# A change to a kernel

A Trainium2 kernel in Tile for eight cores. Each change is traced through the code before it is run; then its result is given, and at the end why.

## The inputs

From the reference program:

~~~python
kernel_name = 'mk_adaln_d1_jaxref_r4_478657'
~~~

The reference program's inputs, by name, type and shape, before any split over the cores:

~~~text
L0_attn_x: bfloat16 [8, 1024, 256]
L0_attn_W_in: bfloat16 [256, 512]
L0_attn_b_in: bfloat16 [512]
L0_attn_conv_w: bfloat16 [256, 1, 4]
L0_attn_conv_b: bfloat16 [256]
L0_attn_W_bc: bfloat16 [256, 32]
L0_attn_b_bc: bfloat16 [32]
L0_attn_W_dt: bfloat16 [256, 256]
L0_attn_b_dt: bfloat16 [256]
L0_attn_A_log: bfloat16 [256, 16]
L0_attn_D: bfloat16 [256]
L0_attn_W_out: bfloat16 [256, 256]
L0_attn_b_out: bfloat16 [256]
L0_attn_ln_g: bfloat16 [256]
L0_attn_ln_b: bfloat16 [256]
L0_ffn_ln_g: bfloat16 [256]
L0_ffn_ln_b: bfloat16 [256]
L0_ffn_aw1: bfloat16 [256, 1024]
L0_ffn_ab1: bfloat16 [1024]
L0_ffn_aw2: bfloat16 [1024, 256]
L0_ffn_ab2: bfloat16 [256]
L0_ffn_gate_w: bfloat16 [256, 6]
L0_ffn_gate_b: bfloat16 [6]
L0_ffn_ew1: bfloat16 [6, 256, 512]
L0_ffn_eb1: bfloat16 [6, 512]
L0_ffn_ew2: bfloat16 [6, 512, 256]
L0_ffn_eb2: bfloat16 [6, 256]
L0_ffn_gens: bfloat16 [4, 256, 256]
L0_ffn_gc_w: bfloat16 [512, 1]
L0_ffn_gc_b: bfloat16 [1]
L0_c: bfloat16 [8, 256]
L0_wmod: bfloat16 [256, 1536]
~~~

## The kernel

This version passes the check below.

~~~python
import math
import concourse.bass as bass
import concourse.tile as tile
from concourse import masks, mybir
F32 = mybir.dt.float32
FH = mybir.dt.float16
FR = mybir.dt.float32r
BF = mybir.dt.bfloat16
A = mybir.AluOpType
AF = mybir.ActivationFunctionType
PSUM = bass.MemoryType.PSUM
CHUNKS = [256, 384, 256, 128]
LA = 2
GRP = 4
T = 1024
D = 256
E = 6
NS = 16
NG = 4
NQ = NS // NG
EPS = 1e-5
EXPM_SQ = 2
EXPM_Q = 6
def input_shard_spec():
    return {
        "L0_attn_x": (("core_a", "core_b", "hbm"), None, None),
        "L0_c": (("core_a", "core_b", "hbm"), None),
        "L0_ffn_gens": (("core_a", "core_b"), None, None),
    }
def kernel(tc, ins, outs):
    nc = tc.nc
    out = outs[0]
    I = {k[3:]: v for k, v in ins.items()}
    from contextlib import ExitStack
    with ExitStack() as es:
        const = es.enter_context(tc.tile_pool(name="const", bufs=1))
        work = es.enter_context(tc.tile_pool(name="work", bufs=1))
        ps = es.enter_context(tc.tile_pool(name="ps", bufs=1, space=PSUM))
        def ct(shape, dt, name):
            return const.tile(shape, dt, name=name)
        def row_bc(name, n, parts=128, eng=None):
            t = ct([parts, n], BF, "rb_" + name)
            src = I[name]
            ap = src[:] if len(src.shape) == 1 else src[:, :].rearrange("a b -> (a b)")
            (eng or nc.sync).dma_start(out=t[:], in_=ap[None, :].broadcast_to([parts, n]))
            return t
        def col(name, k, parts=128, eng=None):
            t = ct([parts, k], BF, "c_" + name)
            src = I[name]
            ap = src[:] if len(src.shape) == 1 else src[:, :].rearrange("a b -> (a b)")
            (eng or nc.sync).dma_start(out=t[:], in_=ap.rearrange("(k p) -> p k", p=parts))
            return t
        bounds = []
        t0 = 0
        for c in CHUNKS:
            bounds.append((t0, c))
            t0 += c
        assert t0 == T
        NC = len(CHUNKS)
        S = [dict() for _ in CHUNKS]
        nt0 = CHUNKS[0] // 128
        sched = es.enter_context(tc.manual_schedule(engines={mybir.EngineType.Activation, mybir.EngineType.DVE, mybir.EngineType.Pool}))
        xt = ct([128, 8, D], BF, "xt")
        xr = I["attn_x"][0, :, :].rearrange("(j p) d -> p j d", p=128)
        nc.sync.dma_start(out=xt[:, 0:nt0, :], in_=xr[:, 0:nt0, :])
        ccol = ct([128, 2], BF, "ccol")
        nc.sync.dma_start(out=ccol[:], in_=I["c"][0, :].rearrange("(k p) -> p k", p=128))
        w_in = work.tile([128, 2, 2 * D], BF, name="w_in", tag="h2", bufs=1)
        winr = I["attn_W_in"][:, :].rearrange("(k p) m -> p k m", p=128)
        nc.sync.dma_start(out=w_in[:, :, 0:D], in_=winr[:, :, 0:D])
        cwb = work.tile([128, D, 4], BF, name="cwb", tag="he", bufs=3)
        nc.sync.dma_start(
            out=cwb[:].rearrange("p c k -> p (c k)"),
            in_=I["attn_conv_w"][:, :, :].rearrange("c o k -> (c o k)")[None, :].broadcast_to([128, 4 * D]),
        )
        a_log = ct([128, 2, NS], BF, "a_log")
        nc.sync.dma_start(out=a_log[:], in_=I["attn_A_log"][:, :].rearrange("(k p) n -> p k n", p=128))
        wmod = work.tile([128, 2, 6 * D], BF, name="wmod", tag="ha", bufs=2)
        wmr = I["wmod"][:, :].rearrange("(k p) m -> p k m", p=128)
        nc.sync.dma_start(out=wmod[:, :, 0 : 2 * D], in_=wmr[:, :, 0 : 2 * D])
        cw5 = ct([5, D], BF, "cw5")
        cb5 = ct([5, D], BF, "cb5")
        nc.vector.memset(cw5[:], 0.0)
        nc.vector.memset(cb5[:], 0.0)
        with nc.allow_non_contiguous_dma(reason="tiny transposed conv taps"):
            nc.sync.dma_start(out=cw5[0:4, :], in_=I["attn_conv_w"][:, :, :].rearrange("c o k -> (o k) c"))
        nc.sync.dma_start(out=cb5[4:5, :], in_=I["attn_conv_b"][:][None, :])
        bin5 = row_bc("attn_b_in", 2 * D, parts=5)
        w_bc = ct([128, 2, 32], BF, "w_bc")
        nc.sync.dma_start(out=w_bc[:], in_=I["attn_W_bc"][:, :].rearrange("(k p) m -> p k m", p=128))
        b_bc = col("attn_b_bc", 1, parts=32)
        w_dt = ct([128, 2, D], BF, "w_dt")
        nc.sync.dma_start(out=w_dt[:], in_=I["attn_W_dt"][:, :].rearrange("(k p) m -> p k m", p=128))
        b_dt = col("attn_b_dt", 2)
        nc.sync.dma_start(out=xt[:, nt0:8, :], in_=xr[:, nt0:8, :])
        nc.sync.dma_start(out=w_in[:, :, D:], in_=winr[:, :, D:])
        d_col = col("attn_D", 2)
        gens = ct([128, 2, D], BF, "gens")
        epst = ct([128, 1], F32, "epst")
        nc.gpsimd.memset(epst[:], EPS)
        mhalf = ct([128, 1], F32, "mhalf")
        nc.gpsimd.memset(mhalf[:], -0.5)
        mone = ct([128, 1], F32, "mone")
        nc.gpsimd.memset(mone[:], -1.0)
        ebase = ct([128, 1], F32, "ebase")
        nc.gpsimd.memset(ebase[:], math.e)
        wz = work.tile([128, 512], BF, name="wz", tag="mT", bufs=1)
        nc.vector.memset(wz[:], 0.0)
        def warm(n):
            p = ps.tile([128, 512], F32, name="warm", tag="moe0", bufs=1)
            for i in range(n):
                nc.tensor.matmul(p[:], wz[:, 0:128], wz[:], start=True, stop=True)
        idf = ct([128, 128], F32, "idf")
        masks.make_identity(nc, idf[:])
        idb = ct([128, 128], BF, "idb")
        nc.gpsimd.tensor_copy(idb[:], idf[:])
        ones = ct([1, 512], BF, "ones")
        nc.gpsimd.memset(ones[:], 1.0)
        ind5 = ct([5, 516], BF, "ind5")
        nc.gpsimd.memset(ind5[:], 1.0)
        nc.gpsimd.affine_select(
            out=ind5[:], in_=ind5[:], compare_op=A.is_ge, fill=0.0, base=-3, pattern=[[1, 516]], channel_multiplier=1
        )
        n1T = ct([128, 2, 4 + T], BF, "n1T")
        nc.gpsimd.memset(n1T[:, :, 0:4], 0.0)
        hlast = ct([128, 2, NQ, NG], BF, "hlast")
        def mm(shape, dt=F32, name="mm", tag="mm"):
            return ps.tile(shape, dt, name=name, tag=tag, bufs=1 if tag.startswith("moe") else 2)
        def w_(shape, dt, name, bufs=1):
            return work.tile(shape, dt, name=name, tag=name, bufs=bufs)
        def rstd_of(mv, nt, name):
            rs = w_([128, nt], F32, "rs_" + name, 4 if name == "1" else 1)
            nc.gpsimd.tensor_tensor(rs[:], mv[:, :, 1], epst[:].broadcast_to([128, nt]), A.add)
            nc.gpsimd.tensor_tensor(rs[:], rs[:], mhalf[:].broadcast_to([128, nt]), A.pow)
            return rs
        def stats(src, nt, name):
            st = w_([128, nt, 6], F32, "st_" + name)
            mv = w_([128, nt, 2], F32, "mv_" + name, 4 if name == "1" else 1)
            for j in range(nt):
                nc.vector.bn_stats(st[:, j], src[j])
            for j in range(nt):
                nc.vector.bn_aggr(mv[:, j], st[:, j])
            return mv
        sc = ct([128, 2], BF, "sc")
        nc.scalar.activation(sc[:], ccol[:], AF.Silu)
        an = ct([128, 2, NS], F32, "an")
        nc.scalar.activation(an[:], a_log[:], AF.Exp)
        sil = ct([128, 1], BF, "sil")
        nc.scalar.activation(sil[:], sc[:, 0:1], AF.Silu)
        warm(11)
        modc = mm([128, 4], name="modc")
        for i in range(4):
            for k in range(2):
                nc.tensor.matmul(
                    modc[:, i : i + 1], wmod[:, k, i * 128 : (i + 1) * 128], sc[:, k : k + 1],
                    start=(k == 0), stop=(k == 1),
                )
        mc = ct([128, 4], F32, "mc")
        wk = work.tile([128, 4, 2, D], BF, name="wk", tag="wb", bufs=1)
        bias5 = ct([5, D], BF, "bias5")
        F0 = {}
        def front_ln(ci):
            t0, tn = bounds[ci]
            nt = tn // 128
            j0 = t0 // 128
            mv = stats([xt[:, j0 + j, :] for j in range(nt)], nt, "1")
            F0[ci] = (mv, rstd_of(mv, nt, "1"))
        def front_n1(ci):
            t0, tn = bounds[ci]
            nt = tn // 128
            j0 = t0 // 128
            mv, rs = F0[ci]
            n1 = w_([128, nt, D], BF, "n1")
            for j in range(nt):
                nc.vector.tensor_scalar(
                    n1[:, j], xt[:, j0 + j], mv[:, j, 0:1], rs[:, j : j + 1], A.subtract, A.mult
                )
            pt = mm([128, 2, tn], BF, name="ptr")
            for j in range(nt):
                for k in range(2):
                    nc.tensor.transpose(pt[:, k, j * 128 : (j + 1) * 128], n1[:, j, k * 128 : (k + 1) * 128], idb[:])
            F0[ci] = pt
        def front_h(ci):
            t0, tn = bounds[ci]
            pt = F0[ci]
            for k in range(2):
                nc.vector.tensor_scalar(
                    n1T[:, k, 4 + t0 : 4 + t0 + tn], pt[:, k], mc[:, 2 + k : 3 + k], mc[:, k : k + 1], A.mult, A.add
                )
        def front_conv_mm(ci, tags=(None, None)):
            t0, tn = bounds[ci]
            s = S[ci]
            s["pc"] = []
            for cti in range(2):
                if tags[cti] is None:
                    p = mm([128, tn], name="pconv")
                else:
                    p = ps.tile([128, tn], F32, name="pconv", tag=tags[cti], bufs=2 if tags[cti] == "hid" else 1)
                cs = slice(cti * 128, (cti + 1) * 128)
                for k in range(2):
                    for tap in range(4):
                        o = 4 + t0 - 3 + tap
                        nc.tensor.matmul(
                            p[:], wk[:, tap, k, cs], n1T[:, k, o : o + tn], start=(tap == 0 and k == 0), stop=False
                        )
                nc.tensor.matmul(p[:], bias5[:, cs], ind5[:, min(t0, 4) : min(t0, 4) + tn], start=False, stop=True)
                s["pc"].append(p)
        def front_silu(ci):
            t0, tn = bounds[ci]
            s = S[ci]
            xc = ct([128, 2, tn], BF, f"xc{ci}")
            for cti in range(2):
                nc.scalar.activation(xc[:, cti], s["pc"][cti][:], AF.Silu)
            s["xc"] = xc
        def front_bc(ci):
            t0, tn = bounds[ci]
            s = S[ci]
            p = mm([32, tn], name="pbc")
            for k in range(2):
                nc.tensor.matmul(p[:], w_bc[:, k], s["xc"][:, k], start=(k == 0), stop=(k == 1))
            s["pbc"] = p
        def front_bc2(ci):
            t0, tn = bounds[ci]
            s = S[ci]
            p = s["pbc"]
            bc = w_([32, tn], BF, "bc")
            nc.vector.tensor_scalar(bc[:], p[:], b_bc[:, 0:1], None, A.add)
            bcd = nc.dram_tensor(f"bcd{ci}", [32, tn], BF)
            nc.sync.dma_start(out=bcd[:, :], in_=bc[:])
            s["bcd"] = bcd
        def front_gate(ci):
            t0, tn = bounds[ci]
            s = S[ci]
            sg = ct([128, 2, tn], BF, f"sg{ci}")
            for cti in range(2):
                p = mm([128, tn], name="pgate")
                cs = slice(D + cti * 128, D + (cti + 1) * 128)
                nc.tensor.matmul(p[:], bin5[0:1, cs], ones[:, 0:tn], start=True, stop=False)
                for k in range(2):
                    nc.tensor.matmul(p[:], w_in[:, k, cs], n1T[:, k, 4 + t0 : 4 + t0 + tn], start=False, stop=(k == 1))
                nc.scalar.activation(sg[:, cti], p[:], AF.Silu)
            s["sg"] = sg
        def front_dt(ci):
            t0, tn = bounds[ci]
            s = S[ci]
            xc = s["xc"]
            dt_ = ct([128, 2, tn], F32, f"dt{ci}")
            for cti in range(2):
                p = mm([128, tn], name="pdt")
                for k in range(2):
                    nc.tensor.matmul(
                        p[:], w_dt[:, k, cti * 128 : (cti + 1) * 128], xc[:, k], start=(k == 0), stop=(k == 1)
                    )
                nc.scalar.activation(dt_[:, cti], p[:], AF.Softplus, bias=b_dt[:, cti : cti + 1])
            s["dt"] = dt_
        def front_u(ci, ueng):
            t0, tn = bounds[ci]
            s = S[ci]
            u = ct([128, 2, tn], BF, f"u{ci}")
            for cti in range(2):
                ueng.tensor_tensor(u[:, cti], s["dt"][:, cti], s["xc"][:, cti], A.mult)
            s["u"] = u
        U = [(ci, nq, cti) for ci in range(NC) for nq in range(NQ) for cti in range(2)]
        UD = [dict() for _ in U]
        NU = len(U)
        def bcload(gi):
            ci, nq, cti = U[gi]
            t0, tn = bounds[ci]
            b = w_([128, 2, NG, tn], BF, "BC", 3)
            for q in range(2):
                r0 = q * 16 + nq * NG
                nc.sync.dma_start(
                    out=b[:, q].rearrange("p n t -> p (n t)"),
                    in_=S[ci]["bcd"][r0 : r0 + NG, :]
                    .rearrange("n t -> (n t)")[None, :]
                    .broadcast_to([128, NG * tn]),
                )
            UD[gi]["BC"] = UD[gi + 1]["BC"] = b
        def exps(gi):
            ci, nq, cti = U[gi]
            t0, tn = bounds[ci]
            dA = w_([128, NG, tn + 2], FH, "dA", 2 * GRP)
            nc.vector.memset(dA[:, :, 0:2], 0.0)
            for n in range(NG):
                nn = nq * NG + n
                nc.scalar.activation(dA[:, n, 2:], S[ci]["dt"][:, cti], AF.Exp, scale=an[:, cti, nn : nn + 1])
            UD[gi]["dA"] = dA
        def ubmul(gi, eng, half=None):
            ci, nq, cti = U[gi]
            t0, tn = bounds[ci]
            BC = UD[gi]["BC"]
            if half in (None, 0):
                uB = w_([128, NG, tn + 2], BF, "uB", 4)
                UD[gi]["uB"] = uB
                if ci == 0:
                    nc.gpsimd.memset(uB[:, :, 0:2], 0.0)
                else:
                    nc.gpsimd.memset(uB[:, :, 0:1], 0.0)
                    nc.gpsimd.tensor_copy(uB[:, :, 1], hlast[:, cti, nq])
            uB = UD[gi]["uB"]
            ns = slice(0, NG) if half is None else slice(half * NG // 2, (half + 1) * NG // 2)
            nn = NG if half is None else NG // 2
            eng.tensor_tensor(
                uB[:, ns, 2:], BC[:, 0, ns], S[ci]["u"][:, cti][:, None, :].broadcast_to([128, nn, tn]), A.mult
            )
        def scan(gi):
            ci, nq, cti = U[gi]
            t0, tn = bounds[ci]
            h = w_([128, NG, tn + 2], BF, "h", 2)
            d = UD[gi]
            nc.vector.tensor_tensor_scan(
                h[:].rearrange("p n t -> p (n t)"),
                d["dA"][:].rearrange("p n t -> p (n t)"),
                d["uB"][:].rearrange("p n t -> p (n t)"),
                0.0,
                A.mult,
                A.add,
            )
            d["h"] = h
        def carry(gi):
            ci, nq, cti = U[gi]
            if ci + 1 < NC:
                nc.gpsimd.tensor_copy(hlast[:, cti, nq], UD[gi]["h"][:, :, CHUNKS[ci] + 1])
        def gmul(gi):
            d = UD[gi]
            nc.vector.tensor_tensor(d["uB"][:, :, 2:], d["h"][:, :, 2:], d["BC"][:, 1], A.mult)
        def ysum(gi):
            ci, nq, cti = U[gi]
            t0, tn = bounds[ci]
            s = S[ci]
            if nq == 0:
                p = ps.tile([128, tn], F32, name="py", tag="py", bufs=2)
                s.setdefault("py", []).append(p)
                nc.tensor.matmul(p[:], diagd[:, cti], s["xc"][:, cti], start=True, stop=False)
            p = s["py"][cti]
            for n in range(NG):
                nc.tensor.matmul(
                    p[:], idb[:], UD[gi]["uB"][:, n, 2:], start=False, stop=(nq == NQ - 1 and n == NG - 1)
                )
            UD[gi].clear()
        W = {}
        def late_loads():
            nc.sync.dma_start(out=gens[:], in_=I["ffn_gens"][0, :, :].rearrange("(k p) m -> p k m", p=128))
            nc.sync.dma_start(out=wmod[:, :, 2 * D :], in_=wmr[:, :, 2 * D :])
            W["w_out"] = ct([128, 2, D], BF, "w_out")
            nc.sync.dma_start(out=W["w_out"][:], in_=I["attn_W_out"][:, :].rearrange("(k p) m -> p k m", p=128))
            W["b_out"] = row_bc("attn_b_out", D, parts=1)
            W["alng"] = row_bc("attn_ln_g", D)
            W["alnb"] = row_bc("attn_ln_b", D)
            W["flng"] = col("ffn_ln_g", 2)
            W["flnb"] = col("ffn_ln_b", 2)
            W["gate_w"] = ct([128, 2, E], BF, "gate_w")
            nc.sync.dma_start(out=W["gate_w"][:], in_=I["ffn_gate_w"][:, :].rearrange("(k p) m -> p k m", p=128))
            W["gate_b"] = row_bc("ffn_gate_b", E, parts=1)
            W["ab1"] = col("ffn_ab1", 8)
            W["eb1"] = ct([128, 24], BF, "eb1")
            nc.sync.dma_start(out=W["eb1"][:], in_=I["ffn_eb1"][:, :].rearrange("e (k p) -> p (e k)", p=128))
            W["ab2"] = row_bc("ffn_ab2", D, parts=1)
            W["gcr"] = row_bc("ffn_gc_w", 2 * D)
            W["gcb"] = row_bc("ffn_gc_b", 1, parts=1)
            W["eb2"] = ct([E, D], BF, "eb2")
            nc.sync.dma_start(out=W["eb2"][:], in_=I["ffn_eb2"][:, :])
            W["aw2"] = ct([128, 8, D], BF, "aw2")
            nc.sync.dma_start(out=W["aw2"][:], in_=I["ffn_aw2"][:, :].rearrange("(k p) m -> p k m", p=128))
        def late_loads2():
            W["aw1"] = ct([128, 2, 4 * D], BF, "aw1")
            nc.sync.dma_start(out=W["aw1"][:], in_=I["ffn_aw1"][:, :].rearrange("(k p) m -> p k m", p=128))
            W["ew1"] = ct([128, E, 2, 512], BF, "ew1")
            W["ew2"] = ct([128, E, 4, D], BF, "ew2")
            for e in range(E):
                nc.sync.dma_start(
                    out=W["ew1"][:, e], in_=I["ffn_ew1"][e, :, :].rearrange("(k p) m -> p k m", p=128)
                )
        def late_loads3():
            for e in range(E):
                nc.sync.dma_start(
                    out=W["ew2"][:, e], in_=I["ffn_ew2"][e, :, :].rearrange("(k p) m -> p k m", p=128)
                )
        P = {}
        modr = ct([128, 6, D], BF, "modr")
        screp = ct([128, 2, 128], BF, "screp")
        def prep_mod(i):
            if i == 1:
                nc.vector.tensor_copy(screp[:], sc[:, :, None].broadcast_to([128, 2, 128]))
            p = mm([128, 512], name="modp")
            for k in range(2):
                nc.tensor.matmul(
                    p[:], screp[:, k], wmod[:, k, i * 512 : (i + 1) * 512], start=(k == 0), stop=(k == 1)
                )
            P[f"modp{i}"] = p
        def prep_mod2(i):
                p = P.pop(f"modp{i}")
                nc.scalar.copy(modr[:, 2 * i : 2 * i + 2, :].rearrange("p a b -> p (a b)"), p[:])
        def prep_tail():
            raw = modr[:, 2:6:3]
            gg = ct([128, 2, D], BF, "gg")
            sgn = work.tile([128, 2, D], BF, name="cl_s", tag="mT", bufs=1)
            nc.vector.tensor_scalar(sgn[:], raw, 0.0, 2.0, A.is_ge, A.mult)
            nc.vector.tensor_scalar(sgn[:], sgn[:], -1.0, None, A.add)
            nc.vector.tensor_tensor(gg[:], raw, sgn[:], A.mult)
            nc.vector.tensor_scalar(gg[:], gg[:], 0.25, None, A.max)
            nc.vector.tensor_tensor(gg[:], gg[:], sgn[:], A.mult)
            ga, gb = gg[:, 0], gg[:, 1]
            gag = ct([128, D], BF, "gag")
            gab = ct([128, D], BF, "gab")
            nc.gpsimd.tensor_tensor(gag[:], ga, W["alng"][:], A.mult)
            nc.gpsimd.tensor_tensor(gab[:], ga, W["alnb"][:], A.mult)
            cb1 = ct([128, D], BF, "cb1")
            nc.vector.tensor_scalar(cb1[:], modr[:, 4], 1.0, None, A.add)
            fl = ct([128, 4], F32, "fl")
            nc.vector.tensor_copy(fl[:, 0:2], W["flng"][:])
            nc.vector.tensor_copy(fl[:, 2:4], W["flnb"][:])
            P.update(gag=gag, gab=gab, cb1=cb1, gb=gb, fl=fl)
        def prep_z(part):
            if part == 0:
                P["vz"] = ct([128, 8], F32, "vz")
                P["junk"] = ct([128, D], BF, "junk")
            vz, junk = P["vz"], P["junk"]
            aw2, gcr = W["aw2"], W["gcr"]
            for m in range(4 * part, 4 * part + 4):
                nc.vector.tensor_tensor_reduce(
                    junk[:], aw2[:, m], gcr[:, 0:D], 1.0, 0.0, A.mult, A.add, vz[:, m : m + 1]
                )
            if part == 0:
                return
            vzb = ct([128, 8], BF, "vzb")
            nc.vector.tensor_copy(vzb[:], vz[:])
            zb = ct([1, 1], F32, "zb")
            nc.vector.tensor_tensor_reduce(junk[0:1, :], W["ab2"][:], gcr[0:1, 0:D], 1.0, 0.0, A.mult, A.add, zb[:])
            zbb = ct([1, 1], BF, "zbb")
            nc.vector.tensor_tensor(zbb[:], zb[:], W["gcb"][:], A.add)
            ab2g = ct([1, D], BF, "ab2g")
            nc.vector.tensor_tensor(ab2g[:], W["ab2"][:], P["gb"][0:1, :], A.mult)
            P.update(vzb=vzb, zbb=zbb, ab2g=ab2g)
        def prep_aw2(half):
            aw2 = W["aw2"]
            hs = slice(half * 2, half * 2 + 2)
            nc.gpsimd.tensor_tensor(aw2[:, hs], aw2[:, hs], P["gb"][:, None, :].broadcast_to([128, 2, D]), A.mult)
        def expm():
            exbuf = work.tile([128, 8, 2, D], FR, name="exbuf", tag="every", bufs=1)
            B, BT, B2T, X, XT, Xb, Y, cbuf = (exbuf[:, i] for i in range(8))
            sB = 1.0 / (1 << EXPM_SQ)
            cf = [1.0 / math.factorial(i) for i in range(2 * EXPM_Q)]
            idr = work.tile([128, 128], FR, name="idr", tag="tmp", bufs=2)
            nc.gpsimd.tensor_copy(idr[:], idf[:])
            cIs = [cbuf[:, i // 2, (i % 2) * 128 : (i % 2) * 128 + 128] for i in range(4)]
            cIs += [Y[:, 0, 0:128]]
            top = work.tile([128, 128], F32, name="etop", tag="tmp", bufs=2)
            nc.gpsimd.tensor_scalar(top[:], idf[:], cf[2 * EXPM_Q - 2], 1.0, A.mult, A.mult)
            for q in range(EXPM_Q - 1):
                nc.gpsimd.tensor_scalar(cIs[q], idf[:], cf[2 * q], 1.0, A.mult, A.mult)
            nc.vector.tensor_scalar(B, gens[:], sB, None, A.mult)
            def transp(src, ident):
                p = mm([128, 2, D], name="ptr32", tag="moe0")
                for i in range(2):
                    for k in range(2):
                        nc.tensor.matmul(
                            p[:, i, k * 128 : (k + 1) * 128], src[:, k, i * 128 : (i + 1) * 128], ident,
                            start=True, stop=True,
                        )
                return p
            def prod(lT, r, diag=None, tag="moe1"):
                p = mm([128, 2, D], name="pprod", tag=tag)
                for i in range(2):
                    for k in range(2):
                        nc.tensor.matmul(
                            p[:, i], lT[:, k, i * 128 : (i + 1) * 128], r[:, k], start=(k == 0),
                            stop=(k == 1 and diag is None),
                        )
                    if diag is not None:
                        nc.tensor.matmul(
                            p[:, i, i * 128 : (i + 1) * 128], idr[:], diag, start=False, stop=True
                        )
                return p
            p = transp(gens, idb[:])
            cT = cf[2 * EXPM_Q - 1] * sB
            nc.vector.tensor_scalar(X, gens[:], cT, None, A.mult)
            for i in range(2):
                bs = slice(i * 128, (i + 1) * 128)
                nc.vector.scalar_tensor_tensor(X[:, i, bs], gens[:, i, bs], cT, top[:], A.mult, A.add)
            yield
            nc.vector.tensor_scalar(BT, p[:], sB, None, A.mult)
            p = prod(B, BT)
            yield
            nc.vector.tensor_copy(B2T, p[:])
            other = Xb
            for q in range(EXPM_Q - 2, -1, -1):
                p = prod(B2T, X, diag=cIs[q])
                yield
                nc.vector.scalar_tensor_tensor(other, gens[:], cf[2 * q + 1] * sB, p[:], A.mult, A.add)
                X, other = other, X
            p = transp(X, idr[:])
            yield
            nc.vector.tensor_copy(XT, p[:])
            for sidx in range(EXPM_SQ):
                last = sidx == EXPM_SQ - 1
                if last:
                    send_ = ct([128, 2, 2 * D], BF, "esend")
                    Yn, YT = send_[:, 0, :].rearrange("p (k d) -> p k d", k=2), send_[:, 1, :].rearrange(
                        "p (k d) -> p k d", k=2
                    )
                else:
                    Yn, YT = Y, cbuf
                p = prod(XT, X)
                yield
                nc.vector.tensor_copy(Yn, p[:])
                p = prod(X, XT)
                yield
                nc.vector.tensor_copy(YT, p[:])
                X, XT = Yn, YT
            ev = work.tile([128, 8, 4 * D], BF, name="ev", tag="every", bufs=1)
            mine = send_[:].rearrange("p a b -> p (a b)")
            with tc.collective(replica_groups=[list(range(8))], shared_outs=[ev[:]], sems=1) as cc:
                (recv,) = cc.sems
                inc = cc.remote_dma_broadcast_einops(ev[:], mine, remote_sem=recv, repeat="R p f -> S p R f")
                cc.wait_inc(recv, inc, acquire=[ev[:]])
            yield
            yield
            yield
            def E_(i, tr):
                return ev[:, 2 * i, (2 * D if tr else 0) : (4 * D if tr else 2 * D)].rearrange(
                    "p (k d) -> p k d", k=2
                )
            V = E_(3, False)
            for i in (2, 1, 0):
                p = prod(E_(i, True), V, tag="mm")
                yield
                Vn = w_([128, 2, D], BF, "eV", 2)
                nc.vector.tensor_copy(Vn[:], p[:])
                V = Vn
            rz = ct([128, 2], F32, "rz")
            for k in range(2):
                nc.vector.tensor_tensor_reduce(
                    P["junk"][:], V[:, k], W["gcr"][:, D : 2 * D], 1.0, 0.0, A.mult, A.add, rz[:, k : k + 1]
                )
            rzb = ct([128, 2], BF, "rzb")
            nc.vector.tensor_copy(rzb[:], rz[:])
            rg = ct([128, 2, D], BF, "rg")
            nc.vector.tensor_tensor(rg[:], V[:], P["gb"][:, None, :].broadcast_to([128, 2, D]), A.mult)
            P.update(rzb=rzb, rg=rg)
        def ln_steps(ci):
            t0, tn = bounds[ci]
            nt = tn // 128
            j0 = t0 // 128
            s = S[ci]
            bcx = lambda r: r[:, None, :].broadcast_to([128, nt, D])
            xb = xt[:, j0 : j0 + nt]
            def l0():
                y2 = work.tile([128, 2, tn], BF, name="y2", tag="mT", bufs=1)
                for cti in range(2):
                    nc.vector.tensor_tensor(y2[:, cti], s["py"][cti][:], s["sg"][:, cti], A.mult)
                s["y2"] = y2
                nc.gpsimd.tensor_tensor(xb, xb, bcx(P["gab"]), A.add)
            def l1():
                y2 = s["y2"]
                s["pr"] = []
                for jp in range((nt + 1) // 2):
                    js = list(range(jp * 2, min(nt, jp * 2 + 2)))
                    pr = mm([128, 2, D], name="pr")
                    for jj, j in enumerate(js):
                        ts = slice(j * 128, (j + 1) * 128)
                        nc.tensor.matmul(pr[:, jj], ones[:, 0:128], W["b_out"][:], start=True, stop=False)
                        for k in range(2):
                            nc.tensor.matmul(pr[:, jj], y2[:, k, ts], W["w_out"][:, k], start=False, stop=False)
                        for k in range(2):
                            nc.tensor.matmul(
                                pr[:, jj, k * 128 : (k + 1) * 128],
                                n1T[:, k, 4 + t0 + j * 128 : 4 + t0 + (j + 1) * 128],
                                idb[:],
                                start=False,
                                stop=(k == 1),
                            )
                        s["pr"].append(pr[:, jj])
            def l2():
                s["mv2"] = stats(s["pr"], nt, "2")
                s["rs2"] = rstd_of(s["mv2"], nt, "2")
            def l3():
                n2 = w_([128, nt, D], BF, "n1")
                x1 = w_([128, nt, D], BF, "x1", 2)
                for j in range(nt):
                    nc.vector.scalar_tensor_tensor(
                        n2[:, j], s["pr"][j], s["mv2"][:, j, 0:1], P["gag"][:], A.subtract, A.mult
                    )
                for j in range(nt):
                    nc.vector.scalar_tensor_tensor(
                        x1[:, j], n2[:, j], s["rs2"][:, j : j + 1], xb[:, j], A.mult, A.add
                    )
                s["mv3"] = stats([x1[:, j] for j in range(nt)], nt, "3")
                s["rs3"] = rstd_of(s["mv3"], nt, "3")
                s["x1"] = x1
            def l4():
                x1 = s["x1"]
                h2 = w_([128, nt, D], BF, "h2")
                for j in range(nt):
                    nc.vector.tensor_scalar(
                        h2[:, j], x1[:, j], s["mv3"][:, j, 0:1], s["rs3"][:, j : j + 1], A.subtract, A.mult
                    )
                nc.vector.tensor_tensor(h2[:], h2[:], bcx(P["cb1"]), A.mult)
                nc.vector.tensor_tensor(h2[:], h2[:], bcx(modr[:, 3]), A.add)
                s["mv4"] = stats([h2[:, j] for j in range(nt)], nt, "4")
                s["rs4"] = rstd_of(s["mv4"], nt, "4")
                s["h2"] = h2
            def l5():
                h2, x1 = s["h2"], s["x1"]
                n4 = w_([128, nt, D], BF, "n1")
                for j in range(nt):
                    nc.vector.tensor_scalar(
                        n4[:, j], h2[:, j], s["mv4"][:, j, 0:1], s["rs4"][:, j : j + 1], A.subtract, A.mult
                    )
                pt = mm([128, 2, tn], BF, name="ptr4")
                for j in range(nt):
                    for k in range(2):
                        nc.tensor.transpose(
                            pt[:, k, j * 128 : (j + 1) * 128], n4[:, j, k * 128 : (k + 1) * 128], idb[:]
                        )
                s["pt"] = pt
            def l6():
                h2, x1 = s["h2"], s["x1"]
                n4T = w_([128, 2, tn], BF, "n4T", 2)
                fl = P["fl"]
                for k in range(2):
                    nc.vector.tensor_scalar(
                        n4T[:, k], s["pt"][:, k], fl[:, k : k + 1], fl[:, 2 + k : 3 + k], A.mult, A.add
                    )
                s.update(n4T=n4T, base=x1)
            def l7():
                h2, x1 = s["h2"], s["x1"]
                nc.gpsimd.tensor_tensor(h2[:], h2[:], bcx(P["gb"]), A.mult)
                nc.gpsimd.tensor_tensor(x1[:], h2[:], x1[:], A.add)
            return [l0, l1, l2, l3, l4, l5, l6, l7]
        def ffn_fns(ci):
            t0, tn = bounds[ci]
            nt = tn // 128
            s = S[ci]
            def logits():
                n4T = s["n4T"]
                pl = mm([128, nt, 8], name="pl")
                for j in range(nt):
                    nc.tensor.matmul(pl[:, j, 0:E], ones[:, 0:128], W["gate_b"][:], start=True, stop=False)
                    for k in range(2):
                        nc.tensor.matmul(
                            pl[:, j, 0:E], n4T[:, k, j * 128 : (j + 1) * 128], W["gate_w"][:, k], start=False,
                            stop=(k == 1),
                        )
                lg = w_([128, nt, 8], F32, "lg")
                nc.gpsimd.memset(lg[:], -1e30)
                s["pl"], s["lg"] = pl, lg
            def route1():
                lg, pl = s["lg"], s["pl"]
                nc.vector.tensor_copy(lg[:, :, 0:E], pl[:, :, 0:E])
                mx = w_([128, nt, 8], F32, "mx")
                for j in range(nt):
                    nc.vector.max(mx[:, j], lg[:, j])
                df = w_([128, nt, 4], F32, "df")
                ex_, e1, p1, th = (df[:, :, i] for i in range(4))
                bc1 = lambda c: c[:].broadcast_to([128, nt])
                g = nc.gpsimd
                g.tensor_tensor(e1, mx[:, :, 1], mx[:, :, 0], A.subtract)
                g.tensor_tensor(ex_, bc1(ebase), e1, A.pow)
                g.tensor_tensor(e1, ex_, bc1(mone), A.subtract)
                g.tensor_tensor(p1, e1, bc1(mone), A.pow)
                g.tensor_tensor(ex_, ex_, p1, A.mult)
                g.tensor_tensor(th, p1, ex_, A.subtract)
                w1 = w_([128, nt, E], F32, "w1")
                w2 = w_([128, nt, E], F32, "w2")
                b3 = lambda a: a[:, :, None].broadcast_to([128, nt, E])
                nc.vector.tensor_tensor(w1[:], lg[:, :, 0:E], b3(mx[:, :, 0]), A.is_ge)
                nc.vector.tensor_tensor(w2[:], lg[:, :, 0:E], b3(mx[:, :, 1]), A.is_ge)
                g.tensor_tensor(w1[:], w1[:], b3(th), A.mult)
                g.tensor_tensor(w2[:], w2[:], b3(ex_), A.mult)
                wtk = w_([128, nt, E], BF, "wtk")
                g.tensor_tensor(wtk[:], w1[:], w2[:], A.add)
                s["wtk"] = wtk
            def route2():
                wtk = s["wtk"]
                pw = mm([E, tn], BF, name="pw")
                for j in range(nt):
                    nc.tensor.transpose(pw[:, j * 128 : (j + 1) * 128], wtk[:, j], idb[:])
                s["pw"] = pw
            def route3():
                wT = w_([E, tn], BF, "wT", 2)
                nc.vector.tensor_copy(wT[:], s["pw"][:])
                wd = nc.dram_tensor(f"wd{ci}", [E, tn], BF)
                nc.sync.dma_start(out=wd[:, :], in_=wT[:])
                wb = w_([128, E, tn], BF, "wb")
                nc.sync.dma_start(
                    out=wb[:].rearrange("p n t -> p (n t)"),
                    in_=wd[:, :].rearrange("n t -> (n t)")[None, :].broadcast_to([128, E * tn]),
                )
                s.update(wT=wT, wb=wb)
            def abel(lo, hi):
                for m in range(lo, hi):
                    if m == 0:
                        s["ha"] = work.tile([128, 8, tn], BF, name="ha", tag="ha", bufs=2)
                    p = ps.tile([128, tn], F32, name="phid", tag="hid", bufs=2)
                    for k in range(2):
                        nc.tensor.matmul(
                            p[:], W["aw1"][:, k, m * 128 : (m + 1) * 128], s["n4T"][:, k], start=(k == 0),
                            stop=(k == 1),
                        )
                    nc.scalar.activation(s["ha"][:, m], p[:], AF.Gelu, bias=W["ab1"][:, m : m + 1])
            def hid(e):
                he = work.tile([128, 4, tn], BF, name="he", tag="he", bufs=3)
                s.setdefault("he", {})[e] = he
                for m in range(4):
                    p = ps.tile([128, tn], F32, name="phid", tag="hid", bufs=2)
                    for k in range(2):
                        nc.tensor.matmul(
                            p[:], W["ew1"][:, e, k, m * 128 : (m + 1) * 128], s["n4T"][:, k], start=(k == 0),
                            stop=(k == 1),
                        )
                    nc.scalar.activation(he[:, m], p[:], AF.Gelu, bias=W["eb1"][:, e * 4 + m : e * 4 + m + 1])
            def wmul(e, eng=None):
                he = s["he"][e]
                (eng or nc.vector).tensor_tensor(
                    he[:], he[:], s["wb"][:, e][:, None, :].broadcast_to([128, 4, tn]), A.mult
                )
            def second(e):
                he = s["he"][e]
                if e == 0:
                    s["pm"] = [ps.tile([128, tn], F32, name=f"pm{i}", tag=f"moe{i}", bufs=1) for i in range(2)]
                    for i in range(2):
                        nc.tensor.matmul(
                            s["pm"][i][:], W["eb2"][:, i * 128 : (i + 1) * 128], s["wT"][:], start=True, stop=False
                        )
                for m in range(4):
                    for i in range(2):
                        nc.tensor.matmul(
                            s["pm"][i][:], W["ew2"][:, e, m, i * 128 : (i + 1) * 128], he[:, m], start=False,
                            stop=(e == E - 1 and m == 3),
                        )
            def fin_m():
                mT = w_([128, 2, tn], BF, "mT")
                for i in range(2):
                    nc.scalar.copy(mT[:, i], s["pm"][i][:])
                s["mT"] = mT
                s["ot"] = w_([128, nt, D], BF, "ot", 2)
                s["tz"] = w_([128, nt, 3], F32, "tz", 2)
                s["pa"] = {}
            def fin_a(j):
                mT = s["mT"]
                ha = s["ha"]
                ts = slice(j * 128, (j + 1) * 128)
                pz = mm([128, 1], name="pz")
                nc.tensor.matmul(pz[:], ones[:, 0:128], P["zbb"][:], start=True, stop=False)
                pa = ps.tile([128, 2, D], F32, name="pa", tag="hid", bufs=2)
                nc.tensor.matmul(pa[:, 0], ones[:, 0:128], P["ab2g"][:], start=True, stop=False)
                for m in range(8):
                    nc.tensor.matmul(pa[:, 0], ha[:, m, ts], W["aw2"][:, m], start=False, stop=(m == 7))
                    nc.tensor.matmul(pz[:], ha[:, m, ts], P["vzb"][:, m : m + 1], start=False, stop=False)
                for k in range(2):
                    nc.tensor.matmul(pa[:, 1], mT[:, k, ts], P["rg"][:, k], start=(k == 0), stop=(k == 1))
                    nc.tensor.matmul(pz[:], mT[:, k, ts], P["rzb"][:, k : k + 1], start=False, stop=(k == 1))
                tz = s["tz"]
                nc.scalar.activation(tz[:, j, 0:1], pz[:], AF.Tanh, scale=0.5)
                s["pa"][j] = pa
            def fin_b(j):
                tz = s["tz"]
                pa = s["pa"][j]
                nc.vector.tensor_scalar(tz[:, j, 1:2], tz[:, j, 0:1], 0.5, 0.5, A.mult, A.add)
                nc.vector.tensor_scalar(tz[:, j, 2:3], tz[:, j, 0:1], -0.5, 0.5, A.mult, A.add)
                tmp = w_([128, D], BF, "tmp", 2)
                nc.scalar.activation(tmp[:], pa[:, 1], AF.Copy, scale=tz[:, j, 1:2])
                nc.gpsimd.tensor_tensor(tmp[:], tmp[:], s["base"][:, j], A.add)
                s["tmp"] = s.get("tmp", {})
                s["tmp"][j] = tmp
            def fin_c(j):
                nc.vector.scalar_tensor_tensor(
                    s["ot"][:, j], s["pa"][j][:, 0], s["tz"][:, j, 2:3], s["tmp"][j][:], A.mult, A.add
                )
            def send():
                every = w_([128, 8, nt * D], BF, "every")
                mine = s["ot"][:].rearrange("p a b -> p (a b)")
                with tc.collective(replica_groups=[list(range(8))], shared_outs=[every[:]], sems=1) as cc:
                    (recv,) = cc.sems
                    inc = cc.remote_dma_broadcast_einops(every[:], mine, remote_sem=recv, repeat="R p f -> S p R f")
                    cc.wait_inc(recv, inc, acquire=[every[:]])
                for r in range(8):
                    nc.sync.dma_start(
                        out=out[r, t0 : t0 + tn, :].rearrange("(j p) d -> p j d", p=128),
                        in_=every[:, r].rearrange("p (j d) -> p j d", j=nt),
                    )
            class Fns:
                pass
            f = Fns()
            f.logits, f.route1, f.route2, f.route3 = logits, route1, route2, route3
            f.abel, f.hid, f.wmul, f.second = abel, hid, wmul, second
            f.fin_m, f.fin_a, f.fin_b, f.fin_c, f.send, f.nt = fin_m, fin_a, fin_b, fin_c, send, nt
            return f
        diagd = ct([128, 2, 128], BF, "diagd")
        def wkmul(k, eng):
            eng.tensor_tensor(
                wk[:, :, k],
                w_in[:, k, 0:D][:, None, :].broadcast_to([128, 4, D]),
                cwb[:].rearrange("p c k -> p k c"),
                A.mult,
            )
        front_ln(0)
        front_n1(0)
        wkmul(0, nc.vector)
        wkmul(1, nc.gpsimd)
        nc.vector.tensor_copy(mc[:, 0:2], modc[:, 0:2])
        nc.vector.tensor_scalar(mc[:, 2:4], modc[:, 2:4], 1.0, None, A.add)
        warm(2)
        front_h(0)
        nc.vector.tensor_tensor(bias5[:], bin5[:, 0:D], cw5[:], A.mult)
        nc.vector.tensor_tensor(bias5[:], bias5[:], cb5[:], A.add)
        front_conv_mm(0)
        front_silu(0)
        nc.vector.tensor_scalar(an[:], an[:], -1.0, None, A.mult)
        for c in range(1, NC):
            front_ln(c)
        front_bc(0)
        front_bc2(0)
        bcload(0)
        bcload(2)
        front_dt(0)
        late_loads()
        front_n1(1)
        front_u(0, nc.vector)
        front_h(1)
        front_n1(2)
        front_h(2)
        front_conv_mm(1, ("hid", "hid"))
        for gi in range(2 * GRP):
            exps(gi)
        ubmul(0, nc.vector)
        ubmul(1, nc.gpsimd)
        BG = {}
        def at(slot, pos, *fns):
            BG.setdefault((slot, pos), []).extend(fns)
        at(0, 1, lambda: front_conv_mm(2, ("moe0", "moe1")), late_loads2)
        at(0, 1, lambda: front_n1(3))
        at(0, 2, lambda: front_h(3))
        for k in range(2):
            at(0, 2, lambda k=k: nc.gpsimd.tensor_tensor(
                diagd[:, k], idb[:], d_col[:, k : k + 1].broadcast_to([128, 128]), A.mult))
        at(2, 1, lambda: prep_mod(1), lambda: prep_mod2(1), lambda: prep_mod(2), lambda: prep_mod2(2))
        at(5, 1, prep_tail)
        at(2, 0, lambda: front_conv_mm(3), lambda: [front_silu(c) for c in range(1, NC)], late_loads3)
        at(3, 0, lambda: front_bc(1))
        at(3, 1, lambda: front_bc2(1), lambda: [front_gate(c) for c in range(2)])
        at(4, 0, lambda: [front_gate(c) for c in range(2, NC)])
        at(4, 1, lambda: [front_dt(c) for c in range(1, NC)])
        at(5, 0, lambda: front_bc(2))
        at(5, 2, lambda: front_u(1, nc.gpsimd))
        at(6, 0, lambda: front_bc2(2))
        at(6, 1, lambda: front_bc(3))
        at(7, 0, lambda: front_bc2(3))
        at(6, 1, lambda: prep_z(0))
        at(7, 1, lambda: prep_z(1))
        at(7, 2, lambda: front_u(2, nc.gpsimd), lambda: front_u(3, nc.gpsimd))
        for i in range(4):
            at(9 + i, 2, lambda i=i: prep_aw2(i))
        ex = expm()
        for i in range(25):
            at(3 + i, 1 if i < 17 else 0, lambda: next(ex, None))
        FN = [ffn_fns(ci) for ci in range(NC)]
        LS = [ln_steps(ci) for ci in range(NC)]
        def lane(ci):
            b = 8 * (ci + 1)
            f = FN[ci]
            L = LS[ci]
            q = lambda fn, *a: (lambda: fn(*a))
            at(b, 2, L[0], L[1])
            at(b + 1, 1, L[2])
            at(b + 2, 0, L[3])
            at(b + 2, 1, L[4])
            at(b + 3, 0, L[5])
            at(b + 3, 1, L[6], f.logits, q(f.abel, 0, 4))
            at(b + 3, 2, q(f.abel, 4, 8))
            at(b + 4, 0, f.route1)
            at(b + 4, 2, L[7])
            at(b + 5, 0, f.route2)
            at(b + 5, 1, f.route3)
            if ci + 2 < NC:
                at(b + 6, 1, q(f.hid, 0))
                at(b + 6, 2, q(f.hid, 1))
                at(b + 7, 0, q(f.hid, 2))
                at(b + 7, 1, q(f.wmul, 0), q(f.second, 0), q(f.hid, 3))
                at(b + 7, 2, q(f.wmul, 1), q(f.second, 1))
                at(b + 8, 0, q(f.wmul, 2, nc.gpsimd), q(f.second, 2))
                at(b + 9, 1, q(f.wmul, 3), q(f.second, 3))
                at(b + 10, 1, q(f.hid, 4))
                at(b + 10, 2, q(f.hid, 5))
                at(b + 11, 1, q(f.wmul, 4), q(f.second, 4))
                at(b + 12, 0, q(f.wmul, 5, nc.gpsimd), q(f.second, 5))
                at(b + 12, 2, f.fin_m)
                pos = [(b + 13 + (i + 2) // 3, (i + 2) % 3) for i in range(9)]
                for j in range(f.nt):
                    at(*pos[j], q(f.fin_a, j))
                    at(*pos[j + 1], q(f.fin_b, j))
                    at(*pos[j + 2], q(f.fin_c, j))
                at(b + 16, 0, f.send)
            else:
                at(b + 4, 2, q(f.hid, 0))
                at(b + 5, 1, q(f.hid, 1))
                at(b + 6, 1, q(f.hid, 2))
                at(b + 7, 1, q(f.wmul, 0), q(f.second, 0))
        for ci in range(NC - 1):
            lane(ci)
        expsched = {6: range(8, 12)}
        for gi in range(8, NU, 4):
            expsched[gi] = range(gi + 4, min(gi + 8, NU))
        def run(gi, pos):
            for f in BG.pop((gi, pos), []):
                f()
        for gi in range(NU):
            for k in expsched.get(gi, ()):
                exps(k)
            if gi > 0:
                carry(gi - 1)
                ysum(gi - 1)
            if gi + LA < NU:
                ubmul(gi + LA, nc.gpsimd, 0)
            run(gi, 0)
            if gi + LA < NU:
                ubmul(gi + LA, nc.gpsimd, 1)
            scan(gi)
            run(gi, 1)
            if gi + 4 < NU and gi % 2 == 0:
                bcload(gi + 4)
            gmul(gi)
            run(gi, 2)
        for key in sorted(BG):
            run(*key)
        f, L, p = FN[NC - 1], LS[NC - 1], FN[NC - 2]
        ysum(NU - 1)
        L[0]()
        L[1]()
        p.wmul(1)
        p.second(1)
        p.hid(3)
        L[2]()
        p.wmul(2)
        p.second(2)
        p.hid(4)
        L[3]()
        p.wmul(3)
        p.second(3)
        p.hid(5)
        L[4]()
        p.wmul(4)
        p.second(4)
        L[5]()
        p.wmul(5)
        p.second(5)
        p.fin_m()
        L[6]()
        f.logits()
        f.abel(0, 4)
        f.route1()
        p.fin_a(0)
        f.route2()
        f.abel(4, 8)
        p.fin_b(0)
        f.route3()
        p.fin_c(0)
        L[7]()
        for j in range(1, p.nt):
            p.fin_a(j)
            p.fin_b(j)
            p.fin_c(j)
        p.send()
        for e in range(E):
            f.hid(e)
            f.wmul(e)
            if e:
                f.second(e - 1)
        f.second(E - 1)
        f.fin_m()
        for j in range(f.nt):
            f.fin_a(j)
            f.fin_b(j)
            f.fin_c(j)
        f.send()
~~~

## The check

Each version is built for the chip and then run in the instruction-level simulator with its race detector on. The run must end, and the outputs must be finite and agree with the reference within bounds. A version can fail by a data race, a semaphore race, a deadlock, NaN or inf, wrong values, a read of memory that it has not written, or a refusal by the build. The simulator fills memory that was never written with NaN and refuses most reads of bytes that still belong to an earlier tile. Tile gives a tile its slot at its first write; tiles of one tag take their slots in the order in which the code first writes them, while other ready work may be reordered; a deadlock over slots is found when the kernel is built. The race detector takes semaphore waits and drains, with what follows from them, as order. Queue order serves between TensorE's matmuls and transposes, except in the row-tile case below; on another engine it does not order a compute instruction's write after an earlier compute instruction's read, whatever the distance. It also counts as data races, when nothing orders them, two engines on one PSUM bank and 32-partition quadrant, reads included; two matmuls from different row tiles of one tiling mode into one bank and quadrant; and two Pool instructions in which different Q7 cores both read or both write the same 16 partitions, the cores being counted from each operand's start partition. A wait on an engine's compute instruction covers its earlier compute instructions. Most reads of SBUF or PSUM bytes last written under another tensor's name are refused, padding included.

## Change 1, to the kernel above

~~~diff
--- before.py
+++ after.py
@@ -516,7 +516,6 @@
                 cc.wait_inc(recv, inc, acquire=[ev[:]])
             yield
             yield
-            yield
             def E_(i, tr):
                 return ev[:, 2 * i, (2 * D if tr else 0) : (4 * D if tr else 2 * D)].rearrange(
                     "p (k d) -> p k d", k=2
@@ -851,10 +850,10 @@
         at(7, 1, lambda: prep_z(1))
         at(7, 2, lambda: front_u(2, nc.gpsimd), lambda: front_u(3, nc.gpsimd))
         for i in range(4):
-            at(9 + i, 2, lambda i=i: prep_aw2(i))
+            at(12 + i, 2, lambda i=i: prep_aw2(i))
         ex = expm()
-        for i in range(25):
-            at(3 + i, 1 if i < 17 else 0, lambda: next(ex, None))
+        for pos in [(i, 1) for i in range(1, 10)] + [(10, 0), (10, 1), (11, 0), (11, 1)] + [(i, 1) for i in range(12, 24)]:
+            at(*pos, lambda: next(ex, None))
         FN = [ffn_fns(ci) for ci in range(NC)]
         LS = [ln_steps(ci) for ci in range(NC)]
         def lane(ci):
@@ -869,39 +868,35 @@
             at(b + 3, 0, L[5])
             at(b + 3, 1, L[6], f.logits, q(f.abel, 0, 4))
             at(b + 3, 2, q(f.abel, 4, 8))
-            at(b + 4, 0, f.route1)
             at(b + 4, 2, L[7])
-            at(b + 5, 0, f.route2)
-            at(b + 5, 1, f.route3)
+            at(b + 3, 2, f.route1)
+            at(b + 4, 1, f.route2)
+            at(b + 5, 0, f.route3)
+            pos = [(b + 6 + i // 3, i % 3) for i in range(20)]
             if ci + 2 < NC:
-                at(b + 6, 1, q(f.hid, 0))
-                at(b + 6, 2, q(f.hid, 1))
-                at(b + 7, 0, q(f.hid, 2))
-                at(b + 7, 1, q(f.wmul, 0), q(f.second, 0), q(f.hid, 3))
-                at(b + 7, 2, q(f.wmul, 1), q(f.second, 1))
-                at(b + 8, 0, q(f.wmul, 2, nc.gpsimd), q(f.second, 2))
-                at(b + 9, 1, q(f.wmul, 3), q(f.second, 3))
-                at(b + 10, 1, q(f.hid, 4))
-                at(b + 10, 2, q(f.hid, 5))
-                at(b + 11, 1, q(f.wmul, 4), q(f.second, 4))
-                at(b + 12, 0, q(f.wmul, 5, nc.gpsimd), q(f.second, 5))
-                at(b + 12, 2, f.fin_m)
-                pos = [(b + 13 + (i + 2) // 3, (i + 2) % 3) for i in range(9)]
+                for e in range(E):
+                    at(*pos[e], q(f.hid, e))
+                    at(*pos[e + 1 + e // 4], q(f.wmul, e), q(f.second, e))
+                at(*pos[8], f.fin_m)
+                pos = pos[12 if ci + 3 < NC else 9:]
                 for j in range(f.nt):
                     at(*pos[j], q(f.fin_a, j))
                     at(*pos[j + 1], q(f.fin_b, j))
                     at(*pos[j + 2], q(f.fin_c, j))
-                at(b + 16, 0, f.send)
+                at(*pos[f.nt + 4], f.send)
             else:
-                at(b + 4, 2, q(f.hid, 0))
-                at(b + 5, 1, q(f.hid, 1))
-                at(b + 6, 1, q(f.hid, 2))
+                at(b + 4, 1, q(f.hid, 0))
+                at(b + 4, 2, q(f.hid, 1))
+                at(b + 5, 1, q(f.hid, 2))
                 at(b + 7, 1, q(f.wmul, 0), q(f.second, 0))
         for ci in range(NC - 1):
             lane(ci)
         expsched = {6: range(8, 12)}
-        for gi in range(8, NU, 4):
-            expsched[gi] = range(gi + 4, min(gi + 8, NU))
+        for gi in range(8, NU - 8, 4):
+            expsched[gi] = range(gi + 4, gi + 8)
+        expsched[NU - 11] = [NU - 4]
+        expsched[NU - 10] = [NU - 3]
+        expsched[NU - 8] = [NU - 2, NU - 1]
         def run(gi, pos):
             for f in BG.pop((gi, pos), []):
                 f()
~~~

### Trace

1. Hunks in order.
 - The `expm` generator loses one `yield` after the collective. Tags "every" and "mm" are touched through the timing of the products that follow.
 - `prep_aw2` moves from slots 9–12 to 12–15. `next(ex)` moves to (1..9,1), (10,0), (10,1), (11,0), (11,1), (12..23,1). PSUM tags "moe0", "moe1", "mm" and SBUF tags "tmp", "every" are touched.
 - In `lane`, `route1`, `route2` and `route3` move earlier. `hid`, `wmul`, `second`, `fin_m`, `fin_a/b/c` and `send` are placed from `pos`, starting at b+6. Tags "he", "hid", "moe0/1", "mT", "mm", "tmp" and "every" are touched.
 - The `else` branch moves `hid(0..2)` earlier.
 - `expsched` is thinned at the end. Tag "dA" (8 slots) is touched.

2. `expm` calls. Call 1 runs to the first `yield` (`transp` written), and call 2 does `prod(B, BT)`. Calls 3–7 are the five diagonal products. Call 8 is `transp(X, idr[:])`, calls 9–12 are the squaring products, and call 13 is the collective. Call 14 is an empty step, calls 15–17 are the `E_` products, and call 18 sets `rg` and `rzb`. By position, call 13 falls at (11,1), 15 at (13,1), 17 at (15,1) and 18 at (16,1). There are 25 positions for 18 calls, and the surplus ends in `next(ex, None)`.

3. Does call 1 at (1,1) clash with `pconv` of chunk 2 in "moe0"? That tile comes from (0,1) and is read by `front_silu(2)` at (2,0). -style conclusion kept: `transp` waits for that ACT read, and by data the read needs only chunk 2's own convolution. The DVE reader of `transp`, `BT`, comes at (2,1). The wait resolves. `prod(B, BT)` in "moe1" waits on the same silu.

4. Are the names that `expm` and `prep_aw2` read set in time? `P["junk"]` comes from `prep_z(0)` at (6,1) and `P["gb"]` from `prep_tail` at (5,1). Call 18 at (16,1) and `prep_aw2` from (12,2) come later. `prep_z(1)` reads raw `aw2` at (7,1), before the scaling. The first `fin_a` is at (18,0), after `prep_aw2(3)` at (15,2) and after `rg`. This closes.

5. "every": `exbuf` has its last read in the final squaring (call 12), before `ev` is written in call 13. `ev` is last read by call 17 at (15,1), and lane 0's `send` is at (20,0). The order is consistent. "tmp": `idr` is last used in call 8, before the first `fin_b`.

6. Positions for lane 0 (b=8): `pos[i]` is (14+i//3, i%3). `hid` runs from (14,0) to (15,2). `wmul`/`second` use indices 1, 2, 3, 4, 6, 7, the last being (16,1). `fin_m` is at index 8, which is (16,2). After `pos[12 ...]`, `fin_a(0)` is at (18,0), `fin_a(1)` at (18,1), and `send` is at index 18, (20,0). "he" has three slots: `hid(3)` needs `second(0)`, index 1, and `hid(5)` needs `second(2)`, index 3. Both come earlier. "moe0/1" went free at (11,1), when call 13 copied the last squaring product.

7. `fin_m` at (16,2) writes `mT = w_([128, 2, tn], BF, "mT")`, tag "mT", one slot. Lane 1 has b=16 and registers `at(b, 2, L[0], L[1])`, also at (16,2). Lanes register in order, so lane 0's `fin_m` runs first and lane 1's `l0` second. `l0` writes `y2 = work.tile([128, 2, tn], BF, name="y2", tag="mT", bufs=1)`, the same tag and the same single slot. So `y2` of chunk 1 can be written only after the last reader of chunk 0's `mT`. Those readers are the matmuls of `fin_a(0)` and `fin_a(1)`, traced later, at (18,0) and (18,1). Can these matmuls run without `y2`?

8. `fin_a(0)` begins `pz = mm([128, 1], name="pz")`, tag "mm", two slots. `pz` receives `mT[:, k, ts]` through `nc.tensor.matmul(pz[:], mT[:, k, ts], P["rzb"]...)`, so the release of `mT` requires `pz` to have a slot. Which "mm" tiles come before it in code? Call 17's product at (15,1) is copied out at (16,1). Next is `l1` of chunk 1 at (16,2): `CHUNKS[1]` is 384, nt=3, so `range((nt + 1) // 2)` makes two `pr` tiles. Between these and (18,0) no other "mm" tile is made, since `hid` uses tag "hid" and `second` uses "moe". First writes within a tag follow code order, so both `pr` tiles take the two slots before `pz`.

9. When do the `pr` tiles go free? Their last readers are `stats(s["pr"], nt, "2")` in `l2` at (17,1) and the `scalar_tensor_tensor` reads in `l3` at (18,0). Those reads need `nc.tensor.matmul(pr[:, jj], y2[:, k, ts], W["w_out"][:, k], ...)`, and so `y2`.

 The cycle is: `y2` waits for the release of `mT`; `mT` waits for `fin_a`'s `pz` matmuls; `pz` waits for a `pr` slot; `pr` waits for the `y2` matmuls. Each link is a data or slot dependency, so reordering on TensorE does not break it. `manual_schedule` on DVE adds a second block, because `y2` stands ahead of `l2` and `l3` there.

10. Could "mm" be larger, or `y2` use another slot? `bufs=1 if tag.startswith("moe") else 2` gives "mm" two slots, and both tiles under "mT" pass `bufs=1`. In the old placement `fin_m` of lane 0 stood at (20,2), after lane 1's `y2` was consumed. Its `fin_a` calls ended before lane 2's `y2` at (24,2). The old order therefore had no such link.

11. Lane 1 against lane 2 repeats the overlap. `fin_m(1)` is at index 8, (24,2), just before lane 2's `l0`. With nt=3, `fin_a(2)` needs a third "hid" tile, `pa`, and hence `fin_c(0)`, a DVE instruction at (25,2), behind the blocked `y2`. That is a second cycle, this one through DVE order.

12. `expsched`: the loop covers 8, 12, 16, 20 and gives units 12–27. Slot 21 adds 28, slot 22 adds 29, and slot 24 adds 30 and 31. `dA` has eight slots: unit 28 needs scan 20, unit 29 scan 21, units 30 and 31 scans 22 and 23. All come earlier. The routes hold too: `route1` at (11,2) follows `logits` at (11,1), and `route3` at (13,0) follows `route2` at (12,1).

13. Weighing: names, index ranges and the `dA` schedule hold. The cycle of steps 7–9 exists on every schedule and is met when slots are assigned at build time, ahead of any run. The second cycle in step 11 would be met later. The forecast is a deadlock over the "mT" and "mm" slots.

Verdict before the run: it deadlocks (chance of passing: 3 in 100).

### Result

The version deadlocked.

~~~text
concourse.bass_interp.DeadlockException: Deadlock detected!
Tile py_1441 (needed by I-1442, InstMatmult from kernel.py::334) is waiting for a slot of tag 'py' (without tag= or offset=, a tile's tag is its name) of pool 'ps' (bufs=2); all of that tag's slots are held by py_903, py_933.
Tile BC_1571 (needed by I-1572, InstDMACopy from kernel.py::272) is waiting for a slot of tag 'BC' (without tag= or offset=, a tile's tag is its name) of pool 'work' (bufs=3); all of that tag's slots are held by BC_1129, BC_1226, BC_1410.
Tile pz_1477 (needed by I-1478, InstMatmult from kernel.py::744) is waiting for a slot of tag 'mm' of pool 'ps' (bufs=2); all of that tag's slots are held by pr_1423, pr_1434.
Tile y2_1419 (needed by I-1420, InstTensorTensor from kernel.py::550) is waiting for a slot of tag 'mT' of pool 'work' (bufs=1); all of that tag's slots are held by mT_1414.
If the tiles on a line above must be live at the same time, raise bufs= for their tag or give some of them another tag.
Core 0, ins I-1421, InstTensorTensor from kernel.py::550 deadlocked waiting for instruction I-1420, InstTensorTensor from kernel.py::550 to start in instruction I-1421
Core 0, ins I-1425, InstMatmult from kernel.py::563 deadlocked waiting for instruction I-1420, InstTensorTensor from kernel.py::550 to complete in instruction I-1425
Core 0, ins I-1426, InstMatmult from kernel.py::563 deadlocked waiting for instruction I-1421, InstTensorTensor from kernel.py::550 to complete in instruction I-1426
Core 0, ins I-1426, InstMatmult from kernel.py::563 deadlocked waiting for instruction I-1425, InstMatmult from kernel.py::563 to start in instruction I-1426
Core 0, ins I-1427, InstMatmult from kernel.py::565 deadlocked waiting for instruction I-1426, InstMatmult from kernel.py::563 to start in instruction I-1427
Core 0, ins I-1428, InstMatmult from kernel.py::565 deadlocked waiting for instruction I-1426, InstMatmult from kernel.py::563 to start in instruction I-1428
[cut]
~~~

## Trying a fix

Steps 7 to 9 found it: y2_1419 waits for mT_1414, pz_1477 for pr_1423 and pr_1434. The py and BC waits likely follow from the stalled y2. Moving y2 to "n4T" cuts this cycle and step 11's, adds no space and keeps the early placement.

~~~diff
--- before.py
+++ after.py
@@ -546,5 +546,5 @@
             xb = xt[:, j0 : j0 + nt]
             def l0():
-                y2 = work.tile([128, 2, tn], BF, name="y2", tag="mT", bufs=1)
+                y2 = work.tile([128, 2, tn], BF, name="y2", tag="n4T", bufs=2)
                 for cti in range(2):
                     nc.vector.tensor_tensor(y2[:, cti], s["py"][cti][:], s["sg"][:, cti], A.mult)
~~~

Each y2 finds a free "n4T" slot: hid(5) of lanes 0 and 1 ends at (15,2) and (23,2), before y2 at (16,2) and (24,2). In the tail only chunk 2 holds a slot, and n4T of chunk 3 follows y2's matmuls. fin_a(0) at (18,0) waits for L[3]'s DVE reads, which need nothing from it. The tile size is equal. A fault hidden behind slot 16 remains the risk; the traced orders favour a pass. Chance of passing: 85 in 100.

The patched version passed the check.

The pass confirms that taking `y2` out of "mT" removes the reported cycle, and that nothing it hid fails the check; the patched version was not run on a chip. Step 11's cycle was never met alone. The patch cures the fault. `y2` now shares two slots with `n4T`, so a chunk's `y2` waits until one of the two is free; in the code's order the earlier `y2` and the `n4T` of two chunks before have been read by then. No part of the change is given up. Tag "n1", of equal size, would likely serve too.

## Why change 1 failed

The deciding rule comes from the check's statement: a tile gets its slot at its first write, and tiles of one tag are first written in code order. A one-slot tag therefore makes its next owner wait for every reader of the present one, and those readers may themselves need slots. The shared tag also stands in the passing kernel, where `fin_m` at (20,2) came after lane 1's `y2` had been used.

On a chip. The build stops while the instructions are being ordered, so no program exists and nothing reaches a chip.

The trace in hindsight. Step 10's "both tiles" under "mT" is a miscount, since `wz` and `cl_s` use that tag too, also with one slot, and both are last read before (8,2). Steps 7 to 9 decided it and hold. Recounted and holding: 18 generator calls in 25 positions, `fin_m` at index 8, `fin_a(0)` at index 12, the `dA` schedule of step 12, and the old (20,2) of step 10.

The second cycle, in step 11, was not reached by the failing build. It rests on DVE keeping code order under `manual_schedule`. The patched version does not have it, because `y2` leaves the "mT" tag.

To carry over. When a change moves a stage earlier across another stage that shares a tag, list the new first-write order of that tag. Where all its slots are held, check that no reader of the holder to be released waits on the next owner, whether through a slot of any tag or through the order that an engine keeps.
